# A change to a kernel

A Trainium2 kernel in raw Bass for eight cores. Each change is traced through the code before it is run; then its result is given, and at the end why.

## The inputs

From the reference program:

~~~python
kernel_name = 'mk_xattn_seq_d2_seqx_r8_c8a5bd'
~~~

The reference program's inputs, by name, type and shape, before any split over the cores:

~~~text
x: float32 [16, 56, 128]
ctx_768: float32 [16, 1500, 96]
mask_BxS_bf0: bool [16, 56]
mask_BxS2_bf0: bool [16, 1500]
L0_xattn_ln1_g: float32 [128]
L0_xattn_ln1_b: float32 [128]
L0_xattn_ln2_g: float32 [128]
L0_xattn_ln2_b: float32 [128]
L0_xattn_ln3_g: float32 [128]
L0_xattn_ln3_b: float32 [128]
L0_xattn_sa_wq: float32 [128, 1024]
L0_xattn_sa_wk: float32 [128, 1024]
L0_xattn_sa_wv: float32 [128, 1024]
L0_xattn_sa_wo: float32 [1024, 128]
L0_xattn_sa_bo: float32 [128]
L0_xattn_ca_wq: float32 [128, 1024]
L0_xattn_ca_wk: float32 [96, 1024]
L0_xattn_ca_wv: float32 [96, 1024]
L0_xattn_ca_wo: float32 [1024, 128]
L0_xattn_ca_bo: float32 [128]
L0_xattn_ff_w1: float32 [128, 1024]
L0_xattn_ff_b1: float32 [1024]
L0_xattn_ff_w2: float32 [512, 128]
L0_xattn_ff_b2: float32 [128]
L1_xattn_ln1_w: float32 [128]
L1_xattn_ln1_b: float32 [128]
L1_xattn_qkv_w: float32 [128, 384]
L1_xattn_qkv_b: float32 [384]
L1_xattn_proj_w: float32 [128, 128]
L1_xattn_proj_b: float32 [128]
L1_xattn_ln2_w: float32 [128]
L1_xattn_ln2_b: float32 [128]
L1_xattn_q_w: float32 [128, 128]
L1_xattn_q_b: float32 [128]
L1_xattn_k_w: float32 [96, 128]
L1_xattn_k_b: float32 [128]
L1_xattn_v_w: float32 [96, 128]
L1_xattn_v_b: float32 [128]
L1_xattn_out_w: float32 [128, 128]
L1_xattn_out_b: float32 [128]
L1_xattn_ln3_w: float32 [128]
L1_xattn_ln3_b: float32 [128]
L1_xattn_mlp1_w: float32 [128, 512]
L1_xattn_mlp1_b: float32 [512]
L1_xattn_mlp2_w: float32 [512, 128]
L1_xattn_mlp2_b: float32 [128]
~~~

## The kernel

This version passes the check below. Parts that the changes do not touch are left out, as marked.

~~~python
from contextlib import ExitStack
import numpy as np
import concourse.bass as bass
from concourse import mybir
F32 = mybir.dt.float32
F32R = mybir.dt.float32r
U8 = mybir.dt.uint8
ALU = mybir.AluOpType
ACT = mybir.ActivationFunctionType
AX = mybir.AxisListType
CORES = 8
B, S, T = 2, 56, 1500
D, C, H = 128, 96, 16
DH0, DH1 = 64, 8
PAIRS = H // 2
SLOT = 64
FF = 512
FB = FF // D
HS = PAIRS * S
UNITS = 2 * B
KP = 125
NC = T // KP
BLK = 500
KPAD, WPAD = 128, 112
NB = T // BLK
PB = BLK // KP
# ... lines 27 to 33 stand in the diff
EPS = 1e-5
PENALTY = -(2.0 ** 100)
FLOOR = 2.0 ** 99
MAX_AT = {12: (1, 1, 1, 1, 2, 1, 1, 2, 1, 1, 0, 0), 9: (1, 1, 1, 1, 1, 1, 1, 1, 1, 0, 0, 0)}
LN_CLOCK, PAIR_CLOCK = 8, 2
# ... lines 39 to 57 stand in the diff
HEADS_BANKS = (5, 7, 0, 1)
PICK_BANKS = (1, 0)
# ... lines 60 to 65 left out
def maxima(layer, u):
    first, end = TILES[layer][u]
    return (end - first) * NB
def pieces(layer, u):
    return sum(maxima(layer, k) + 1 for k in range(u))
FIRST = {
# ... lines 72 to 74 left out
    "ca": {"q": 2, "qc": UNITS, "qhi": UNITS, "qf": UNITS, "qlo": UNITS, "piece": pieces(0, UNITS),
           "free": pieces(0, UNITS), "neg": UNITS, "s": NC * UNITS, "p": NC * UNITS, "ph": NC * UNITS,
           "pv": NC * UNITS, "pl": (NC - len(BY_POOL)) * UNITS, "pl_pool": len(BY_POOL) * UNITS, "o": UNITS,
           "heads": GROUPS, "inv": GROUPS, "on": GROUPS, "oT": GROUPS, "aT": GROUPS - 1,
           "qs": 0, "qb": 0, "qr": 0},
# ... lines 80 to 87 stand in the diff
        "L1_xattn_mlp2_b"]
def program(nc, a, out):
# ... lines 90 to 96 left out
    def sem(name):
        name = run_of(name)[0]
        if name not in sems:
            sems[name] = ctx.enter_context(nc.semaphore(name.replace(".", "_")))
        return sems[name]
    def upto(name, value):
        shared, run = run_of(name)
        stage, _, what = shared.partition(".")
        return sem(name), value + run * FIRST.get(stage, {}).get(what, 1)
    with ctx:
        def sb(name, shape, dt=F32):
            return ctx.enter_context(nc.sbuf_tensor(name, shape, dt))
        ps = ctx.enter_context(nc.psum_tensor("ps", [128, 8, 512], F32))
# ... lines 110 to 112 left out
        ones = sb("ones", [128, 1])
# ... lines 114 to 116 left out
        var, rstd = sb("var", [128, 1]), sb("rstd", [128, 1])
        norm, hT = sb("norm", [128, D]), sb("hT", [D, 128])
# ... lines 119 to 132 stand in the diff
        k_bd = sb("k_bd", [128, B, PAIRS, 2, S])
        v_bd1 = sb("v_bd1", [128, B, PAIRS, 2, DH1])
        probs = sb("probs", [128, H, SLOT])
        pT_s = sb("pT_s", [128, PAIRS, 128])
        heads = sb("heads", [128, H, DH0])
        heads1 = sb("heads1", [128, H, DH1])
# ... lines 139 to 158 stand in the diff
        gate = sb("gate", [D, FB, 128])
        idle = sb("idle", [128, 128])
        warm = sb("warm", [128, 1])
        with ExitStack() as start:
# ... lines 163 to 166 left out
            sa_wq, sa_wk, sa_wv, ca_wq = (early(n, [D, H * DH0]) for n in ("sa_wq", "sa_wk", "sa_wv", "ca_wq"))
            sa_wo, ca_wkT = early("sa_wo", [128, PAIRS, D]), early("ca_wkT", [128, PAIRS, C])
# ... lines 169 to 177 stand in the diff
            at += k
        def v(i, name, k=0):
            return col[f"L{i}_xattn_{name}"][:, k:k + 1]
        def batch(t, b):
            return t[:, b * SLOT:(b + 1) * SLOT]
        def half(par):
            return slice(par * SLOT, (par + 1) * SLOT)
        def tokens(bank_cols):
            return bank_cols.rearrange("p (n b s) -> p b n s", b=B, s=SLOT)[:, :, :, 0:S]
        def load(sp):
# ... lines 188 to 199 left out
            sp.dma_start(full[:, :], a["full"]).then_inc(sem("layer1_in"), 16)
            sp.dma_start(low_rows[:, :], a["low_rows"]).then_inc(sem("layer1_in"), 16)
# ... lines 202 to 215 left out
        def keep_clock_pe(pe, bank, times):
            for _ in range(times):
                pe.matmul(ps[:, bank, 0:128], idle[:, :], idle[:, :], start=True, stop=True)
        def ln_dve(dve, n, g, b_, bank=7, meanwhile=(), src=None):
# ... lines 220 to 242 left out
        def ln_pe(pe, n, bank=7):
# ... lines 244 to 367 left out
            act.copy(c_hi[b][:, k * BLK:(k + 1) * BLK], ps[0:CA, CTX_BANKS[b][k], 0:BLK]).then_inc(sem("c_hi"), 1)
# ... lines 369 to 371 left out
                              c_hi[b][0:C, k * BLK:(k + 1) * BLK].bitcast(F32), ALU.subtract).then_inc(sem("c_lo"), 1)
# ... lines 373 to 387 left out
        def tile(layer, u, t):
            w = TILE[layer]
            b = u % B
            return q_hi[0:C, 2 * b:2 * b + 2, :, :].rearrange("p e h s -> p (e h s)")[:, t * w:(t + 1) * w]
# ... lines 392 to 434 left out
        def shift_pe(pe, layer, u):
# ... lines 436 to 438 left out
            for i, (t, rows_, to) in enumerate(shift_parts(layer, u)):
                bank = g % 2 if u > 0 or i < 2 else 1 - g % 2
# ... lines 441 to 444 left out
        def shift_dve(dve, layer, u):
            n, g = f"ca{layer}", pieces(layer, u) + maxima(layer, u)
            dve.wait_ge(*upto(n + ".piece", g + 1))
            width = 2 * TILE[layer] if u == 0 else HS
            dve.tensor_copy(shift_row(layer, u)[:, 0:width], ps[0:1, g % 2, 0:width]).then_inc(sem(n + ".free"), 1)
        def shift_row(layer, u):
            return unit(q_hi[ONE:ONE + 1], u, 1)
        def first_shift_act(act, layer):
            n, width = f"ca{layer}", 2 * TILE[layer]
# ... lines 454 to 456 left out
        def scores_first_pe(pe, layer, u, c):
# ... lines 458 to 460 left out
            b, keys = u % B, slice(c * KP, (c + 1) * KP)
            dst = ps[0:KP, 2 + g % 3, 0:HS]
            pe.matmul(dst, c_hi[b][0:C, keys], unit(q_lo, u, C), start=True, stop=False)
            pe.matmul(dst, c_lo[b][:, keys], unit(q_hi, u, C), start=False, stop=False)
        def scores_shifted_pe(pe, layer, u, c):
            n, g = f"ca{layer}", NC * u + c
            b, keys = u % B, slice(c * KP, (c + 1) * KP)
            pe.matmul(ps[0:KP, 2 + g % 3, 0:HS], c_hi[b][0:ONE + 1, keys], unit(q_hi, u, ONE + 1), start=False, stop=True
                      ).then_inc(sem(n + ".s"), 1)
        def exp_chunk_act(act, layer, g, scale):
            n = f"ca{layer}"
            act.wait_ge(*upto(n + ".s", g + 1))
# ... lines 473 to 485 stand in the diff
        def low(eng, g, signal):
            eng.wait_ge(*upto("ca0.ph", g + 1))
            eng.tensor_tensor(p_lo[g % DEPTH][:, :], pT[g % DEPTH][:, :], p_hi[g % DEPTH][:, :].bitcast(F32), ALU.subtract
                              ).then_inc(sem("ca0" + signal), 1)
        def lows_before(g, by_pool):
            return sum((k % NC in BY_POOL) == by_pool for k in range(g + 1))
        def values_pe(pe, g):
# ... lines 493 to 500 left out
            if c == 0 and u == UNITS - 1:
                pe.wait_ge(*upto("ca0.on", 2))
            high, lows = p_hi[g % DEPTH], p_lo[g % DEPTH]
            dst = ps[0:ONE + 1, 6 + u % 2, 0:HS]
            pe.matmul(dst, cv_hi[b][:, c, :], high[:, :], start=(c == 0), stop=False)
# ... lines 506 to 534 stand in the diff
            pe.wait_ge(*upto("ca0.o", B * (j // 2 + 1)))
# ... lines 536 to 541 left out
            mm.then_inc(sem("ca0.heads"), 1)
        def heads0_cross_dve(dve, j):
            of = slice(j * GH, (j + 1) * GH)
            dve.wait_ge(*upto("ca0.heads", j + 1))
            dve.reciprocal(den[:, of], of_group(j)[:, :, DH0]).then_inc(sem("ca0.inv"), 1)
# ... lines 547 to 571 stand in the diff
                mm = pe.transpose(ps[:, TURN_BANKS[j], (m % 4) * 128:(m % 4 + 1) * 128],
                                  heads[:, 2 * m:2 * m + 2, :].rearrange("p r d -> p (r d)"), ident[:, :])
            mm.then_inc(sem("ca0.oT"), 1)
        def headsT_out(copy, eng, j, groups):
            eng.wait_ge(*upto("ca0.oT", j + groups))
            at = 2 * j % 4 * 128
            copy(aT[:, 2 * j:2 * (j + groups), :].rearrange("p m k -> p (m k)"),
                 ps[:, TURN_BANKS[j], at:at + groups * 256]).then_inc(sem("ca0.aT"), 1)
# ... lines 580 to 589 left out
        def project_cross1_pe(pe):
            keep_clock_pe(pe, 4, 4)
            pe.wait_ge(*upto("ca1.on", 2))
# ... lines 593 to 601 left out
        def maxima_at(layer, u, c):
            at = MAX_AT[maxima(layer, u)]
            return range(sum(at[:c]), sum(at[:c + 1]))
        def cross0_pe(pe):
            n, layer = "ca0", 0
            pe.wait_ge(*upto("ca0.qf", UNITS))
            for g in range(NC * UNITS):
# ... lines 609 to 615 left out
                if c == 0:
                    pe.wait_ge(*upto(n + ".free", pieces(layer, u + 1)))
# ... lines 618 to 640 left out
            keep_clock_pe(pe, 6, 1)
            headsT_pe(pe, 3)
# ... lines 643 to 664 stand in the diff
            pe.wait_ge(*upto("ca0.qlo", queries_before(0, 0)))
# ... lines 666 to 668 left out
        def cross0_act(act):
            for g in range(NC * UNITS):
# ... lines 671 to 691 stand in the diff
                if u + 1 < UNITS:
# ... lines 693 to 703 left out
            for j in (2, 3):
# ... lines 705 to 718 stand in the diff
            for g in range(NC * UNITS):
# ... lines 720 to 728 left out
        def context_queries0_pe(pe, k):
            if k == 0:
                pe.wait_ge(*upto("ca_wk_in", 16))
            if k in (1, 2):
                pe.wait_ge(*upto("c_lo", NB + k + 1))
# ... lines 734 to 740 left out
        def first_maxima0_pe(pe):
            context_queries0_pe(pe, 0)
            context_queries0_pe(pe, 1)
            pe.wait_ge(*upto("c_lo", NB + 1))
            for k in range(MAXIMA // 2):
                pe.wait_ge(*upto("ca0.qhi", (1, 2, 2, 3)[(2 * k + 1) // NB]))
# ... lines 747 to 756 left out
                if k not in (1, 2, 3):
                    keep_clock_pe(pe, 5, PAIR_CLOCK)
# ... lines 759 to 817 stand in the diff
                                  ).then_inc(sem("ca1.free"), 1)
        def first_pair1_pe(pe, k):
            if k >= 2:
                pe.wait_ge(*upto("ca1.free", 2 * k - 2))
# ... lines 822 to 896 stand in the diff
            act.wait_ge(*upto("layer1_in", LAYER1))
            act.copy(k_wr[:, 0, :, :], k_w[:, :, :]).then_inc(sem("keys.w_hi"), 1)
        def keys_weights_pool(pool):
            pool.wait_ge(*upto("keys.w_hi", 1))
            pool.tensor_tensor(k_wr[:, 1, :, :], k_w[:, :, :], k_wr[:, 0, :, :].bitcast(F32), ALU.subtract
# ... lines 902 to 924 stand in the diff
            b, k = i // NB, i % NB
            for j in chunks:
                keys = slice((PB * k + j) * KP, (PB * k + j + 1) * KP)
                dst = ps[0:KP, VALUE_BANKS[i], j * D:(j + 1) * D]
                pe.matmul(dst, c_hi[b][0:ONE + 1, keys].bitcast(F32), v_w[:, :], start=True, stop=False)
                mm = pe.matmul(dst, c_lo[b][:, keys].bitcast(F32), v_w[0:C, :], start=False, stop=True)
            if chunks[-1] == PB - 1:
                mm.then_inc(sem("vals.T"), 1)
        def values_act(act, i):
            b, k = i // NB, i % NB
            act.wait_ge(*upto("vals.T", i + 1))
            dst = vals[:, b, PB * k:PB * (k + 1), :, :].rearrange("p c g d -> p (c g) d")
            src = ps[0:KP, VALUE_BANKS[i], :].rearrange("p (n d) -> p n d", d=PAIR_DIMS)
            act.copy(dst[:, :, 0:PAIR_DIMS], src).then_inc(sem("vals.done"), 1)
        def values_rest_pool(pool):
            pool.wait_ge(*upto("ca0.qc", UNITS))
            flat = vals[:, :, :, :, :].rearrange("p b c g d -> p (b c g) d")
            pool.memset(flat[:, :, PAIR_DIMS + 1:TILE_COLS], 0.0).then_inc(sem("vals.ones"), 1)
            pool.memset(flat[:, :, PAIR_DIMS], 1.0).then_inc(sem("vals.ones"), 1)
        def query_blocks0(eng, copy, j, par, signal):
            eng.wait_ge(*upto("ca0.q", j + 1))
            src = ps[half(par), 6 + j, :].rearrange("p (m b s) -> p m b s", b=B, s=SLOT)[:, :, :, 0:S]
            copy(q_bd0[half(par), 4 * j:4 * j + 4, par, :, :], src).then_inc(sem(signal), 1)
        def group(t, k):
            return t[0:C, k // 2::2, 4 * (k % 2):4 * (k % 2) + 4, :]
        def split_queries0_act(act, k):
            act.wait_ge(*upto("ca0.qc", k + 1))
            src = ps[0:C, 2 + k, 0:HS].rearrange("p (h b s) -> p b h s", b=B, s=S)
# ... lines 953 to 1004 left out
        scale0, scale1 = DH0 ** -0.5, DH1 ** -0.5
# ... lines 1006 to 1077 left out
        def constants_pool(pool, late):
            if not late:
                pool.memset(idle[:, :], 0.0).then_inc(sem("idle"), 1)
                pool.memset(ones[:, :], 1.0).then_inc(sem("ones"), 1)
# ... lines 1082 to 1088 left out
            pool.memset(n4[:, :, :], 0.0).then_inc(sem("n4_zero"), 1)
            pool.memset(o_sb[:, :, :, :], 1.0).then_inc(sem("o_ones"), 1)
# ... lines 1091 to 1097 left out
        def _(pool):
# ... lines 1099 to 1111 left out
                split_queries0_pool(pool, k)
            rows_lo_pool(pool, 1)
# ... lines 1114 to 1119 stand in the diff
            for i in range(3):
                keys_pool(pool, i)
            ln_pool(pool, "ln3")
            biased_pool(pool, "sa1", 3, 3)
            for i in (3, 4):
                keys_pool(pool, i)
            for i in range(5, 8):
# ... lines 1127 to 1136 stand in the diff
        def _(act):
            load_small(act)
            act.wait_ge(*upto("ones", 1))
            act.activation(warm[:, :], ones[:, :], ACT.Exp).then_inc(sem("warm"), 1)
# ... lines 1141 to 1172 left out
            act.activation(warm[:, :], ones[:, :], ACT.Gelu).then_inc(sem("warm"), 1)
# ... lines 1174 to 1178 left out
            act.activation(warm[:, :], ones[:, :], ACT.Exp).then_inc(sem("warm"), 1)
# ... lines 1180 to 1183 left out
            keys_act(act, 5)
            exp_act(act, "sa1", 0, scale1)
# ... lines 1186 to 1201 stand in the diff
            ff_act(act, 1)
        @block.vector
        def _(dve):
            dve.memset(k_bd[:, :, :, :, :], 0.0).then_inc(sem("k_zero"), 1)
# ... lines 1206 to 1258 left out
        def _(pe):
# ... lines 1260 to 1289 left out
            pe.wait_ge(*upto("keys.f", 2))
            ln_pe(pe, "ln2", 6)
            values_chunk_pe(pe, 0, (2, 3))
            pe.wait_ge(*upto("ln2.hT", 1))
# ... lines 1294 to 1299 left out
            pe.wait_ge(*upto("ln3.hT", 1))
# ... lines 1301 to 1306 left out
            pe.wait_ge(*upto("keys.f", 6))
            keys_pe(pe, 7)
            values1_pe(pe)
# ... lines 1310 to 1323 stand in the diff
            ln_pe(pe, "ln5")
            keep_clock_pe(pe, 6, 1)
            pe.wait_ge(*upto("ln5.hT", 1))
            ff_pe(pe, 1)
def laid_out(inputs):
    def w(name):
        return np.ascontiguousarray(inputs[name])
    def blocks(m):
        return np.ascontiguousarray(m.reshape(-1, 128, m.shape[1]).transpose(1, 0, 2))
    f32 = np.float32
    def of_heads(m, bias):
# ... lines 1335 to 1342 stand in the diff
    for t in range(GROUPS):
        for r in range(2):
            for d in range(DH1):
                pick[t, DH1 * r + d, r, t, d] = 1.0
            pick[t, PAIR_DIMS, r, t, DH1] = 1.0
# ... lines 1348 to 1371 stand in the diff
        "cols": np.concatenate([q_b.reshape(2, D).T if n == "q_b_rows" else w(n).reshape(k, D).T
                                for n, k in COLS], axis=1),
# ... lines 1374 to 1408 left out
~~~

## The check

Each version is built for the chip and then run in the instruction-level simulator with its race detector on. The run must end, and the outputs must be finite and agree with the reference within bounds. A version can fail by a data race, a semaphore race, a deadlock, NaN or inf, wrong values, a read of memory that it has not written, or a refusal by the build. The simulator fills memory that was never written with NaN and refuses most reads of bytes that still belong to an earlier tile.

## Change 1, to the kernel above

~~~diff
--- before.py
+++ after.py
@@ -27,7 +27,7 @@
 QT = 2 * S
 TILE = (128, QT)
 BATCH_TILES = 2 * HS // TILE[0]
-TILES = (((0, 4), (0, 4), (4, BATCH_TILES), (4, BATCH_TILES)), ((0, 4),) * UNITS)
+TILES = (((0, 4), (0, 4), (4, BATCH_TILES), (4, BATCH_TILES)), ((0, 6), (0, 6), (0, 4)))
 MAXIMA = 4 * NB
 ONE, QKB, MASK = 96, 97, 98
 CA = MASK + 1
@@ -39,19 +39,24 @@
 AHEAD = 3
 LAG = 3
 DEPTH = LAG + 1
-PAIR_DEPTH = 3
 TILE_COLS, PAIR_DIMS = 32, 2 * DH1
 BY_POOL = (1, 3, 5, 7, 9)
 NEG_AT, ROW_AT, SHIFT_AT = 9, 10, 11
-OUT_AT, PAIR_OUT_AT = 3, 2
-LAST_PAIR = NC - 2
+OUT_AT = 3
 HEADS_AT = (NC * B + 4, NC * B + 5)
-PICKS_AT, LAST_PICKS_AT = NC * (B + 1) + 2, NC * (B + 1) + 8
 TURN_AT, TURNED_AT = 8, 9
-SCORE_BANKS = (2, 4)
-TILE_HEADS = 4
+PARTS = B + 1
+ROW_TILES, TILE_ROWS = 4, 32
+TILE_HEADS = (3, 3, 2)
+PART_AT = (0, 2 * 3 * S, 4 * 3 * S, 4 * 3 * S + 4 * S)
+MASK_ROW = 25
+STEP_CHUNKS = 3
+STEPS = NC // STEP_CHUNKS
+SCORE_BANK = 2
+VALUE_SUMS = (6, 7, 6)
+PICKS_AT = 2 * STEPS + 2
 FIRST_BANKS = (0, 6)
-KEY_BANKS = (3, 6, 4, 4, 5, 5, 4, 5, 2, 6, 3, 5)
+KEY_BANKS = (3, 6, 4, 4, 5, 5, 4, 5, 2)
 VALUE_BANKS = (7, 3, 1, 4, 3, 5)
 GROUPS = 4
 GH = H // GROUPS
@@ -80,8 +85,8 @@
     "ff": {"h": 2 * FB, "g": FB, "u": FB, "x": 0},
 }
 COLW = sum(k for _, k in COLS)
-FULL = (("qkv_w", 3 * D), ("proj_w", D), ("out_w", D), ("hmask", H), ("hmask2", TILE_HEADS), ("causal", S),
-        ("v_pick", 2 * GROUPS * (DH1 + 1)), ("q_w", 2 * D))
+FULL = (("qkv_w", 3 * D), ("proj_w", D), ("out_w", D), ("hmask", H), ("hmask6", 6), ("causal", S),
+        ("v_pick", 2 * GROUPS * (DH1 + 1)), ("v_pick2", 2 * 2 * (DH1 + 1)), ("q_w", 2 * D))
 FULL_AT = tuple((name, sum(k for _, k in FULL[:i]), k) for i, (name, k) in enumerate(FULL))
 FULL_WIDTH = sum(k for _, k in FULL)
 ROWS = ["L0_xattn_sa_bo", "L0_xattn_ca_bo", "L0_xattn_ff_b2", "L1_xattn_proj_b", "L1_xattn_out_b",
@@ -119,14 +124,14 @@
         ca_wo = sb("ca_wo", [128, PAIRS, D])
         ca_wv = sb("ca_wv", [WPAD, H, DH0 + 1])
         w1, w2 = sb("w1", [D, 2 * FF]), sb("w2", [D, FB, D])
-        full, low_rows = sb("full", [128, FULL_WIDTH]), sb("low_rows", [WPAD, 3 * D])
+        full, low_rows = sb("full", [128, FULL_WIDTH]), sb("low_rows", [WPAD, 4 * D])
         in_full = {name: full[:, at:at + k] for name, at, k in FULL_AT}
         qkv_w, proj_w, out_w = in_full["qkv_w"], in_full["proj_w"], in_full["out_w"]
-        hmask, hmask2, causal = in_full["hmask"], in_full["hmask2"], in_full["causal"]
-        v_pick = in_full["v_pick"].rearrange("p (r d) -> p r d", r=2)
+        hmask, hmask6, causal = in_full["hmask"], in_full["hmask6"], in_full["causal"]
+        v_pick, v_pick2 = (in_full[n].rearrange("p (r d) -> p r d", r=2) for n in ("v_pick", "v_pick2"))
         q_w = in_full["q_w"].rearrange("p (e d) -> p e d", e=2)
         v_w = low_rows[0:ONE + 1, 0:D]
-        k_w = low_rows[0:CA, D:3 * D].rearrange("p (e d) -> p e d", e=2)
+        k_w = low_rows[0:CA, D:4 * D].rearrange("p (e d) -> p e d", e=3)
         m1, m2 = sb("m1", [D, FF]), sb("m2", [D, FB, D])
         qT = sb("qT", [128, PAIRS, 128])
         aT = qT
@@ -139,20 +144,18 @@
         hmax, den = sb("hmax", [128, H]), sb("den", [128, H])
         mask_s, mask_k = sb("mask_s", [128, S], U8), sb("mask_k", [KPAD, B, NC], U8)
         pen_s = sb("pen_s", [128, S])
-        k_wr = sb("k_wr", [CA, 2, 2, D], F32R)
+        k_wr = sb("k_wr", [CA, 2, 3, D], F32R)
         ctxa = [sb(f"ctxa{b}", [128, NC, CA]) for b in range(B)]
         c_hi = [sb(f"c_hi{b}", [CA, T], F32R) for b in range(B)]
         c_lo = [sb(f"c_lo{b}", [C, T], F32R) for b in range(B)]
         q_bd = sb("q_bd", [128, PAIRS * 2 * B * S])
         q_bd0 = q_bd[:, :].rearrange("p (m r b s) -> p m r b s", m=PAIRS, r=2, b=B)
-        q_rows = q_bd[:, :].rearrange("p (t u h s) -> p t u h s", t=2, u=UNITS, h=TILE_HEADS)
-        q_base, q_full = q_rows[:, 0], q_rows[:, 1]
-        q_r = sb("q_r", [128, UNITS, TILE_HEADS, S], F32R)
-        n4 = sb("n4", [128, 2, 128])
+        q_base, q_full = q_bd[:, 0:PART_AT[3]], q_bd[:, PART_AT[3]:2 * PART_AT[3]]
+        q_r = sb("q_r", [128, PART_AT[3]], F32R)
+        n4 = sb("n4", [128, 3, 128])
         pmax, nmax = sb("pmax", [128, B, BATCH_TILES, NB + 1]), sb("nmax", [128, B, BATCH_TILES])
-        flat_k = k_bd[:, :, :, :, :].rearrange("p b m r s -> p (b m r s)")
-        pT_pair = [sb(f"pT{i}", [KP, 2 * HS])[:, :] for i in range(DEPTH // 2)] + [flat_k[0:KP, 0:2 * HS]]
-        pT = [pT_pair[i // 2][:, i % 2 * HS:(i % 2 + 1) * HS] for i in range(DEPTH)]
+        pT0 = sb("pT0", [KP, STEP_CHUNKS * 12 * S])
+        pT = [pT0[:, i * HS:(i + 1) * HS] for i in range(DEPTH)]
         p_hi = [sb(f"p_hi{i}", [KP, HS], F32R) for i in range(DEPTH)]
         p_lo = [sb(f"p_lo{i}", [KP, HS], F32R) for i in range(DEPTH)]
         o_sb = sb("o_sb", [128, H, B, SLOT])
@@ -169,9 +172,11 @@
             v_bd = early("v_bd", [128, B, PAIRS, 2, DH0])
             q_f = early("q_f", [C, UNITS, PAIRS, S])
             q_hi, q_lo = (early(n, [ONE + 1, UNITS, PAIRS, S], F32R) for n in ("q_hi", "q_lo"))
-        k_t = sb("k_t", [128, UNITS, T])
+        k_t = sb("k_t", [128, PARTS, T])
+        sb("beside_values", [128, 2 * NC * (ONE + 1) * 2 - PARTS * T])
         vals = sb("vals", [KP, B, NC, PAIRS, TILE_COLS])
-        k_r = sb("k_r", [128, UNITS, T], F32R)
+        k_r = sb("k_r", [128, PARTS, T], F32R)
+        pT_step = [pT0[:, :], sb("pT1", [KP, STEP_CHUNKS * 12 * S])[:, :]]
         col, at = {}, 0
         for name, k in COLS:
             col[name] = cols[:, at:at + k]
@@ -473,13 +478,15 @@
             if g >= DEPTH:
                 act.wait_ge(*upto("ca0.pv", g - DEPTH + 1))
             act.activation(pT[g % DEPTH], ps[0:KP, 2 + g % 3, 0:HS], ACT.Exp, scale=scale).then_inc(sem(n + ".p"), 1)
-        def exp_pair_act(act, p):
+        def exp_step_act(act, p):
+            u = p // STEPS
+            cols_ = STEP_CHUNKS * TILE_HEADS[u] * S
             act.wait_ge(*upto("ca1.s", p + 1))
-            if p >= PAIR_DEPTH:
-                act.wait_ge(*upto("ca1.pv", p - PAIR_DEPTH + 1))
-            act.activation(pT_pair[p % PAIR_DEPTH].rearrange("p (j x) -> p j x", j=2),
-                           ps[0:KP, SCORE_BANKS[p % 2]:SCORE_BANKS[p % 2] + 2, 0:HS], ACT.Exp, scale=scale1
-                           ).then_inc(sem("ca1.p"), 1)
+            if p >= 2:
+                act.wait_ge(*upto("ca1.pv", p - 1))
+            act.activation(pT_step[p % 2][:, 0:ROW_TILES * cols_].rearrange("p (k r x) -> p r k x", k=STEP_CHUNKS, r=ROW_TILES),
+                           ps[0:KP, SCORE_BANK:SCORE_BANK + ROW_TILES, 0:cols_].rearrange("p r (k x) -> p r k x", k=STEP_CHUNKS),
+                           ACT.Exp, scale=scale1).then_inc(sem("ca1.p"), 1)
         def high_act(act, g):
             act.wait_ge(*upto("ca0.p", g + 1))
             act.copy(p_hi[g % DEPTH][:, :], pT[g % DEPTH][:, :]).then_inc(sem("ca0.ph"), 1)
@@ -506,29 +513,51 @@
             pe.matmul(dst, cv_lo[b][:, c, :], high[:, :], start=False, stop=False)
             pe.matmul(dst, cv_hi[b][:, c, :], lows[:, :], start=False, stop=(c == NC - 1)
                       ).then_inc(sem("ca0.pv"), 1)
-        def value_pair_pe(pe, n):
-            u, c = 2 * n // NC, 2 * n % NC + 1
+        def value_pe(pe, bank, t, at, b, c, pair, probs_, first):
+            return pe.matmul(ps[TILE_COLS * t:TILE_COLS * (t + 1), bank, at:at + QT], vals[:, b, c, pair, :], probs_,
+                             start=first, stop=(c >= NC - 2))
+        def value_step_pe(pe, n):
+            u, first = n // STEPS, n % STEPS * STEP_CHUNKS
+            chunks, bank = range(first, first + STEP_CHUNKS), VALUE_SUMS[u]
+            pe.wait_ge(*upto("ca1.p", n + 1))
+            if u < B:
+                pe.wait_ge(*upto("vals.done", NB * u + chunks[-1] // PB + 1))
+            if n == 0:
+                pe.wait_ge(*upto("vals.ones", 2))
+            if n == 2 * STEPS:
+                pe.wait_ge(*upto("ca1.o", 1))
+            def probs_of(c, pair):
+                at = ((c - first) * (6, 6, 4)[u] + pair) * QT
+                return pT_step[n % 2][:, at:at + QT]
+            for c in chunks:
+                for t in range(4):
+                    if u < B:
+                        mm = value_pe(pe, bank, t, 0, u, c, t, probs_of(c, t), c == 0)
+                    else:
+                        mm = value_pe(pe, bank, t, 0, t // 2, c, 6 + t % 2, probs_of(c, t), c == 0)
+            if u < B:
+                for c in chunks:
+                    for i in range(2):
+                        mm = value_pe(pe, bank, 2 * (c % 2) + i, QT, u, c, 4 + i, probs_of(c, 4 + i), False)
+            mm.then_inc(sem("ca1.pv"), 1)
+        def output_act(act, u):
             e, b = u // B, u % B
-            pe.wait_ge(*upto("ca1.p", n + 1))
-            if c % PB == 1 and u < B:
-                pe.wait_ge(*upto("vals.done", NB * u + c // PB + 1))
-            if c == 1 and u == 0:
-                pe.wait_ge(*upto("vals.ones", 2))
-            if c == 1 and u >= 2:
-                pe.wait_ge(*upto("ca1.o", u - 1))
-            for k in (c - 1, c):
-                for t in range(GROUPS):
-                    at = (t // 2 * 2 + (k + 1 - c)) * 2 * QT + t % 2 * QT
-                    mm = pe.matmul(ps[TILE_COLS * t:TILE_COLS * (t + 1), 6 + u % 2, 0:QT],
-                                   vals[:, b, k, GROUPS * e + t, :], pT_pair[n % PAIR_DEPTH][:, at:at + QT],
-                                   start=(k == 0), stop=(k == NC - 1))
-            mm.then_inc(sem("ca1.pv"), 1)
-        def output_act(act, layer, u):
-            n, e, b = f"ca{layer}", u // B, u % B
-            act.wait_ge(*upto(n + ".pv", (NC, NC // 2)[layer] * (u + 1)))
-            k, heads_ = ((ONE + 1, PAIRS), (128, 2))[layer]
-            act.copy(o_sb[0:k, 8 * e:8 * e + heads_, b, 0:S],
-                     ps[0:k, 6 + u % 2, 0:heads_ * S].rearrange("p (h s) -> p h s", s=S)).then_inc(sem(n + ".o"), 1)
+            act.wait_ge(*upto("ca0.pv", NC * (u + 1)))
+            act.copy(o_sb[0:ONE + 1, 8 * e:8 * e + PAIRS, b, 0:S],
+                     ps[0:ONE + 1, 6 + u % 2, 0:HS].rearrange("p (h s) -> p h s", s=S)).then_inc(sem("ca0.o"), 1)
+        def output1_act(act, u):
+            act.wait_ge(*upto("ca1.pv", STEPS * (u + 1)))
+            if u < B:
+                act.copy(o_sb[:, 0:4, u, 0:S], ps[:, VALUE_SUMS[u], 0:2 * QT].rearrange("p (h s) -> p h s", s=S)
+                         ).then_inc(sem("ca1.o"), 1)
+                return
+            act.wait_ge(*upto("o_zero", 1))
+            for b in range(B):
+                act.copy(o_sb[half(b), 4:6, b, 0:S], ps[half(b), VALUE_SUMS[u], 0:QT].rearrange("p (h s) -> p h s", s=S)
+                         ).then_inc(sem("ca1.o"), 1)
+        def output_zeros_pool(pool):
+            pool.wait_ge(*upto("ca0.heads", 2))
+            pool.memset(o_sb[:, 4:6, :, 0:S], 0.0).then_inc(sem("o_zero"), 1)
         def of_group(j):
             return ps[:, HEADS_BANKS[j], 0:GH * (DH0 + 1)].rearrange("p (h d) -> p h d", h=GH)
         def heads0_cross_pe(pe, j):
@@ -547,25 +576,26 @@
             dve.wait_ge(*upto("ca0.inv", j + 1))
             dve.tensor_tensor(heads[:, of, :], of_group(j)[:, :, 0:DH0],
                               den[:, of].unsqueeze(2).broadcast_to([128, GH, DH0]), ALU.mult).then_inc(sem("ca0.on"), 1)
-        PICK = GROUPS * (DH1 + 1)
-        def pick_pe(pe, e, b):
-            rows_, of = (slice(0, 128), slice(0, B)) if b is None else (half(b), slice(b, b + 1))
-            pe.wait_ge(*upto("ca1.o", B * e + (B if b is None else b + 1)))
+        def pick_pe(pe, e):
+            pe.wait_ge(*upto("ca1.o", (2, 4)[e]))
+            width = (GROUPS + 2, 2)[e] * (DH1 + 1)
             for r in range(2):
-                mm = pe.matmul(ps[rows_, PICK_BANKS[e], r * PICK:(r + 1) * PICK],
-                               o_sb[:, 8 * e + r, of, :].rearrange("p b s -> p (b s)"), v_pick[:, r, :],
-                               start=True, stop=True)
-            if b is None or b == B - 1:
-                mm.then_inc(sem("ca1.heads"), 1)
+                at = r * width
+                for slot, pick in (((r, v_pick), (2 + r, v_pick2)), ((4 + r, v_pick2),))[e]:
+                    k = pick.shape[2]
+                    mm = pe.matmul(ps[:, PICK_BANKS[e], at:at + k], o_sb[:, slot, :, :].rearrange("p b s -> p (b s)"),
+                                   pick[:, r, :], start=True, stop=True)
+                    at += k
+            mm.then_inc(sem("ca1.heads"), 1)
         def picked_dve(dve, e):
-            of = slice(8 * e, 8 * e + 8)
-            src = ps[:, PICK_BANKS[e], 0:2 * PICK].rearrange("p (r t d) -> p r t d", r=2, t=GROUPS)
+            of, pairs = (slice(0, 12), slice(12, 16))[e], (6, 2)[e]
+            src = ps[:, PICK_BANKS[e], 0:2 * pairs * (DH1 + 1)].rearrange("p (r t d) -> p r t d", r=2, t=pairs)
             inv = den[:, of].rearrange("p (r t) -> p r t", r=2)
             dve.wait_ge(*upto("ca1.heads", e + 1))
             dve.reciprocal(inv, src[:, :, :, DH1]).then_inc(sem("ca1.inv"), 1)
             dve.wait_ge(*upto("ca1.inv", e + 1))
             dve.tensor_tensor(heads1[:, of, :].rearrange("p (t r) d -> p r t d", r=2), src[:, :, :, 0:DH1],
-                              inv.unsqueeze(3).broadcast_to([128, 2, GROUPS, DH1]), ALU.mult).then_inc(sem("ca1.on"), 1)
+                              inv.unsqueeze(3).broadcast_to([128, 2, pairs, DH1]), ALU.mult).then_inc(sem("ca1.on"), 1)
         def headsT_pe(pe, j):
             pe.wait_ge(*upto("ca0.on", max(j, 1) + 1))
             for m in (2 * j, 2 * j + 1):
@@ -643,22 +673,20 @@
             project_cross0_pe(pe, (4, 5), 2)
             project_cross0_pe(pe, (6, 7), 3)
         def cross1_pe(pe):
-            for p in range(NC * UNITS // 2):
-                u, c = 2 * p // NC, 2 * p % NC
-                if p >= 2:
-                    value_pair_pe(pe, p - 2)
-                scores1_pair_pe(pe, p)
-                if u + 1 < UNITS and c == LAST_PAIR:
+            for p in range(PARTS * STEPS):
+                u, s = p // STEPS, p % STEPS
+                scores1_step_pe(pe, p)
+                maxima1_pair_pe(pe, slots_at(p)[0])
+                if p >= 1:
+                    value_step_pe(pe, p - 1)
+                maxima1_pair_pe(pe, slots_at(p)[1])
+                if s == STEPS - 1 and u + 1 < PARTS:
                     shift1_pe(pe, u + 1)
-                maxima1_pair_pe(pe, p + 1)
-                if 2 * p == PICKS_AT:
-                    pick_pe(pe, 0, None)
-                if 2 * p == LAST_PICKS_AT:
-                    pick_pe(pe, 1, 0)
-            value_pair_pe(pe, NC * UNITS // 2 - 2)
-            value_pair_pe(pe, NC * UNITS // 2 - 1)
+                if p == PICKS_AT:
+                    pick_pe(pe, 0)
+            value_step_pe(pe, PARTS * STEPS - 1)
             keep_clock_pe(pe, 3, 4)
-            pick_pe(pe, 1, 1)
+            pick_pe(pe, 1)
             project_cross1_pe(pe)
         def first_scores_pe(pe, layer, c):
             pe.wait_ge(*upto("ca0.qf", c + 1))
@@ -671,21 +699,20 @@
                 u, c = g // NC, g % NC
                 exp_chunk_act(act, 0, g, scale0)
                 if u > 0 and c == OUT_AT:
-                    output_act(act, 0, u - 1)
+                    output_act(act, u - 1)
                 high_act(act, g)
                 if u == B and c == TURNED_AT:
                     headsT_out(act.copy, act, 0, 2)
-            output_act(act, 0, UNITS - 1)
+            output_act(act, UNITS - 1)
             keys_act(act, 0)
             headsT_out(act.copy, act, 2, 1)
             headsT_out(act.copy, act, 3, 1)
         def cross1_act(act):
-            for p in range(NC * UNITS // 2):
-                u, c = 2 * p // NC, 2 * p % NC
-                exp_pair_act(act, p)
-                if u > 0 and c == PAIR_OUT_AT:
-                    output_act(act, 1, u - 1)
-            output_act(act, 1, UNITS - 1)
+            for p in range(PARTS * STEPS):
+                exp_step_act(act, p)
+                if p > 0 and p % STEPS == 0:
+                    output1_act(act, p // STEPS - 1)
+            output1_act(act, PARTS - 1)
         def cross0_dve(dve):
             for g in range(NC * UNITS):
                 u, c = g // NC, g % NC
@@ -705,14 +732,14 @@
                 heads0_cross_dve(dve, j)
         def cross1_dve(dve):
             maxima1_pair_dve(dve, 0)
-            for p in range(NC * UNITS // 2):
-                u, c = 2 * p // NC, 2 * p % NC
-                if u + 1 < UNITS and c == LAST_PAIR:
+            for p in range(PARTS * STEPS):
+                u, s = p // STEPS, p % STEPS
+                for slot in slots_at(p):
+                    maxima1_pair_dve(dve, slot)
+                if s == STEPS - 1 and u + 1 < PARTS:
                     negated1_dve(dve, u + 1)
                     shift1_dve(dve, u + 1)
-                maxima1_pair_dve(dve, p + 1)
-                if 2 * p == PICKS_AT:
-                    picked_dve(dve, 0)
+            picked_dve(dve, 0)
             picked_dve(dve, 1)
             headsT1_dve(dve)
         def cross_pool(pool):
@@ -759,59 +786,72 @@
             shift_pe(pe, 0, 0)
             keep_clock_pe(pe, 5, PAIR_CLOCK)
         def query1_pe(pe):
-            for e in range(2):
-                mm = pe.matmul(ps[:, 7, e * 128:(e + 1) * 128], q_w[:, e, :], hT[:, :], start=True, stop=True)
+            pe.matmul(ps[:, 7, 0:128], q_w[:, 0, :], hT[:, :], start=True, stop=True).then_inc(sem("ca1.q"), 1)
+            for b in range(B):
+                mm = pe.matmul(ps[half(b), 7, 128:128 + SLOT], q_w[:, 1, half(b)], batch(hT, b), start=True, stop=True)
             mm.then_inc(sem("ca1.q"), 1)
-        def of_tokens(b):
-            return slice(b * SLOT, b * SLOT + S)
-        def spread(t):
-            return t.unsqueeze(1).broadcast_to([128, TILE_HEADS, S])
-        def head_rows():
-            return hmask2[:, :].unsqueeze(2).broadcast_to([128, TILE_HEADS, S])
+        def part(t, u):
+            return t[:, PART_AT[u]:PART_AT[u + 1]]
+        def of_part(t, u):
+            return part(t, u).rearrange("p (t h s) -> p t h s", t=2, s=S)
+        def spread(t, heads_):
+            return t.unsqueeze(1).unsqueeze(1).broadcast_to([128, 2, heads_, S])
+        def head_rows(heads_):
+            return hmask6[:, :].rearrange("p (t h) -> p t h", t=2)[:, :, 0:heads_].unsqueeze(3).broadcast_to(
+                [128, 2, heads_, S])
         def first_query1_dve(dve):
             dve.wait_ge(*upto("ca1.q", 1))
-            dve.scalar_tensor_tensor(q_r[:, 0, :, :], spread(ps[:, 7, of_tokens(0)]), col["q_b_rows"][:, 0:1],
-                                     head_rows(), ALU.add, ALU.mult).then_inc(sem("ca1.qr"), 1)
+            rounded = part(q_r, 0).rearrange("p (h s) -> p h s", s=S)
+            for of in (slice(0, 2), slice(2, 6)):
+                n = of.stop - of.start
+                dve.scalar_tensor_tensor(rounded[:, of, :], ps[:, 7, 0:S].unsqueeze(1).broadcast_to([128, n, S]),
+                                         col["q_b_rows"][:, 0:1],
+                                         hmask6[:, of].unsqueeze(2).broadcast_to([128, n, S]), ALU.add, ALU.mult
+                                         ).then_inc(sem("ca1.qr"), 1)
         def query1_act(act):
-            act.wait_ge(*upto("ca1.qr", 1))
-            for e in range(2):
-                act.activation(qT[:, 1 + e, :], ps[:, 7, e * 128:(e + 1) * 128], ACT.Identity,
+            act.wait_ge(*upto("ca1.qr", 2))
+            act.wait_ge(*upto("ca1.q", 2))
+            for e, width in ((0, 128), (1, SLOT)):
+                act.activation(qT[:, 1 + e, 0:width], ps[:, 7, e * 128:e * 128 + width], ACT.Identity,
                                bias=col["q_b_rows"][:, e:e + 1]).then_inc(sem("ca1.qs"), 1)
         def query_rows_pool(pool, u):
             e, b = u // B, u % B
             pool.wait_ge(*upto("ca1.qs", e + 1))
-            pool.tensor_tensor(q_base[:, u, :, :], spread(qT[:, 1 + e, of_tokens(b)]), head_rows(), ALU.mult
-                               ).then_inc(sem("ca1.qb"), 1)
+            pool.tensor_tensor(of_part(q_base, u), spread(qT[:, 1 + e, b * SLOT:b * SLOT + S], TILE_HEADS[u]),
+                               head_rows(TILE_HEADS[u]), ALU.mult).then_inc(sem("ca1.qb"), 1)
         def rounded_query1_act(act, u):
             act.wait_ge(*upto("ca1.qb", u + 1))
-            act.copy(q_r[:, u, :, :], q_base[:, u, :, :]).then_inc(sem("ca1.qr"), 1)
-        def row_tile(t, j, u):
-            return t[half(j), u, :, :].rearrange("p h s -> p (h s)")
-        def piece1(i):
+            act.copy(part(q_r, u), part(q_base, u)).then_inc(sem("ca1.qr"), 1)
+        def piece1(u, i):
             j, pair, k = i % 2, i // 2 // NB, i // 2 % NB
-            return j, pair, k, 2 * j + pair
+            return j, pair, k, TILE_HEADS[u] * j + pair
         def maximum1_pe(pe, u, i, bank):
-            j, pair, k, t = piece1(i)
-            pe.matmul(ps[0:QT, bank, 0:BLK], row_tile(q_r, j, u)[:, pair * QT:(pair + 1) * QT],
+            j, pair, k, t = piece1(u, i)
+            pe.matmul(ps[0:QT, bank, 0:BLK], part(q_r, u)[half(j), pair * QT:(pair + 1) * QT],
                       k_r[half(j), u, k * BLK:(k + 1) * BLK], start=True, stop=True).then_inc(sem("ca1.piece"), 1)
+        SLOTS = (maxima(1, 1) + maxima(1, 2)) // 2
+        SLOTS_AT = ((1, 2), (3, 4), (5, 6), (7, 8), (9, 10), (11, 12), (13, None), (14, None))
+        def slots_at(p):
+            return SLOTS_AT[p] if p < len(SLOTS_AT) else (None, None)
         def pair1(slot):
-            for i in (2 * slot, 2 * slot + 1):
-                yield 1 + i // MAXIMA, i % MAXIMA
+            u, first = (1, 0) if slot < maxima(1, 1) // 2 else (2, maxima(1, 1) // 2)
+            for i in (2 * (slot - first), 2 * (slot - first) + 1):
+                yield u, i
         def maxima1_pair_pe(pe, slot):
-            if slot >= (UNITS - 1) * MAXIMA // 2:
+            if slot is None:
                 return
             for u, i in pair1(slot):
                 g = pieces(1, u) + i
                 if i == 0:
-                    pe.wait_ge(*upto("ca1.qr", u + 1))
+                    pe.wait_ge(*upto("ca1.qr", u + 2))
                     pe.wait_ge(*upto("keys.r", NB * (u + 1)))
                 pe.wait_ge(*upto("ca1.free", g - 1))
                 maximum1_pe(pe, u, i, g % 2)
         def maxima1_pair_dve(dve, slot):
-            if slot >= (UNITS - 1) * MAXIMA // 2:
+            if slot is None:
                 return
             for u, i in pair1(slot):
-                j, pair, k, t = piece1(i)
+                j, pair, k, t = piece1(u, i)
                 g = pieces(1, u) + i
                 dve.wait_ge(*upto("ca1.piece", g + 1))
                 dve.tensor_reduce(pmax[0:QT, u % B, t, k:k + 1], ps[0:QT, g % 2, 0:BLK], AX.X, ALU.max
@@ -822,75 +862,74 @@
             for i in (2 * k, 2 * k + 1):
                 maximum1_pe(pe, 0, i, FIRST_BANKS[k % 2] + i % 2)
         def first_maxima1_dve(dve):
-            for k in range(MAXIMA // 2):
+            for k in range(maxima(1, 0) // 2):
                 bank = FIRST_BANKS[k % 2]
-                j, pair, block_, t = piece1(2 * k)
+                j, pair, block_, t = piece1(0, 2 * k)
                 dve.wait_ge(*upto("ca1.piece", 2 * k + 2))
-                dve.tensor_reduce(pmax[0:QT, 0, t:t + 3:2, block_], ps[0:QT, bank:bank + 2, 0:BLK], AX.X, ALU.max
+                dve.tensor_reduce(pmax[0:QT, 0, t:t + 4:3, block_], ps[0:QT, bank:bank + 2, 0:BLK], AX.X, ALU.max
                                   ).then_inc(sem("ca1.free"), 2)
         def negated1_dve(dve, u):
-            dve.wait_ge(*upto("ca1.free", pieces(1, u) + MAXIMA))
+            n = TILE_HEADS[u]
+            dve.wait_ge(*upto("ca1.free", pieces(1, u) + maxima(1, u)))
             if u > 0:
                 dve.wait_ge(*upto("ca1.piece", pieces(1, u)))
             else:
                 dve.wait_ge(*upto("floors", 1))
                 dve.wait_ge(*upto("n4_zero", 1))
-            dve.tensor_reduce(n4[0:QT, :, :].rearrange("p i (j z) -> p j i z", j=2)[:, :, :, 0],
-                              pmax[0:QT, u % B, 0:4, 0:NB + 1].rearrange("p (j i) k -> p j i k", j=2),
-                              AX.X, ALU.max, negate=True).then_inc(sem("ca1.neg"), 1)
+            to = n4[0:QT, 0:n, :].rearrange("p i (j t z) -> p t j i z", j=2, t=2)
+            for t in range(2):
+                dve.tensor_reduce(to[:, t, :, :, 0],
+                                  pmax[0:QT, u % B, 0:2 * n, 0:NB + 1].rearrange("p (j i) k -> p j i k", j=2),
+                                  AX.X, ALU.max, negate=True).then_inc(sem("ca1.neg"), 1)
         def shift1_pe(pe, u):
-            g = pieces(1, u) + MAXIMA
-            pe.wait_ge(*upto("ca1.neg", u + 1))
+            g = pieces(1, u) + maxima(1, u)
+            pe.wait_ge(*upto("ca1.neg", 2 * u + 2))
             pe.wait_ge(*upto("ca1.free", g - 1))
-            for pair in range(2):
+            for pair in range(TILE_HEADS[u]):
                 mm = pe.matmul(ps[:, g % 2, pair * QT:(pair + 1) * QT], n4[0:QT, pair, :], ident[0:QT, 0:QT],
                                start=True, stop=True)
             mm.then_inc(sem("ca1.piece"), 1)
         def shift1_dve(dve, u):
-            g = pieces(1, u) + MAXIMA
+            g = pieces(1, u) + maxima(1, u)
             dve.wait_ge(*upto("ca1.piece", g + 1))
             dve.wait_ge(*upto("ca1.qb", u + 1))
-            dve.tensor_tensor(q_full[:, u, :, :].rearrange("p h s -> p (h s)"), ps[:, g % 2, 0:2 * QT],
-                              q_base[:, u, :, :].rearrange("p h s -> p (h s)"), ALU.add).then_inc(sem("ca1.free"), 1)
-        def scores1_pair_pe(pe, p):
-            u, c = 2 * p // NC, 2 * p % NC
+            dve.tensor_tensor(part(q_full, u), ps[:, g % 2, 0:TILE_HEADS[u] * QT], part(q_base, u), ALU.add
+                              ).then_inc(sem("ca1.free"), 1)
+        def row_tile(r):
+            return slice(TILE_ROWS * r, TILE_ROWS * (r + 1))
+        def scores1_step_pe(pe, p):
+            u, c = p // STEPS, p % STEPS * STEP_CHUNKS
+            width = TILE_HEADS[u] * S
             if c == 0:
                 pe.wait_ge(*upto("keys.f", NB * (u + 1)))
                 pe.wait_ge(*upto("ca1.free", pieces(1, u + 1)))
-            if p < 2:
-                pe.wait_ge(*upto("vals.done", UNITS + 1 + p))
+            if p == 0:
+                pe.wait_ge(*upto("vals.done", 2 * NB))
             else:
-                pe.wait_ge(*upto("ca1.p", p - 1))
-            for k in range(2):
+                pe.wait_ge(*upto("ca1.p", p))
+            for k in range(STEP_CHUNKS):
                 keys = slice((c + k) * KP, (c + k + 1) * KP)
-                for j in range(2):
-                    mm = pe.matmul(ps[0:KP, SCORE_BANKS[p % 2] + j, k * 2 * QT:(k + 1) * 2 * QT],
-                                   k_t[half(j), u, keys], row_tile(q_full, j, u), start=True, stop=True)
+                for r in range(ROW_TILES):
+                    mm = pe.matmul(ps[0:KP, SCORE_BANK + r, k * width:(k + 1) * width], k_t[row_tile(r), u, keys],
+                                   part(q_full, u)[row_tile(r), r % 2 * width:(r % 2 + 1) * width],
+                                   start=True, stop=True)
             mm.then_inc(sem("ca1.s"), 1)
         def first_maxima1_pe(pe):
-            values_chunk_pe(pe, 3, (2, 3))
             pe.wait_ge(*upto("ca1.qr", 1))
             pe.wait_ge(*upto("keys.r", NB))
             pe.wait_ge(*upto("vals.done", 3))
-            for k in range(MAXIMA // 2):
+            for k in range(maxima(1, 0) // 2):
                 if k == 1:
                     pe.wait_ge(*upto("ca1.qs", 2))
-                    pe.wait_ge(*upto("keys.f", 10))
+                    pe.wait_ge(*upto("ca1.qr", 2))
+                    pe.wait_ge(*upto("keys.f", 9))
                 first_pair1_pe(pe, k)
                 if k == 0:
-                    keys_pe(pe, 11)
-                elif k == 1:
-                    pe.wait_ge(*upto("keys.f", 11))
-                    values_chunk_pe(pe, 4, (0, 1))
-                elif k == 2:
-                    values_chunk_pe(pe, 4, (2, 3))
-                elif k == 3:
-                    pe.wait_ge(*upto("keys.f", 12))
-                    values_chunk_pe(pe, 5, (0, 1))
-                elif k == 4:
-                    values_chunk_pe(pe, 5, (2, 3))
+                    values_chunk_pe(pe, 3, (3,))
+                elif k < 5:
+                    values_chunk_pe(pe, 4, (k - 1,))
                 else:
-                    keep_clock_pe(pe, 2, 3 * PAIR_CLOCK)
+                    values_chunk_pe(pe, 5, (k - 5,))
             shift1_pe(pe, 0)
             maxima1_pair_pe(pe, 0)
         def keys_weights_act(act):
@@ -902,23 +941,25 @@
                                ).then_inc(sem("keys.w_lo"), 1)
         def key_block(i):
             u, k = i // NB, i % NB
-            return u, u // B, u % B, slice(k * BLK, (k + 1) * BLK)
+            return u, slice(k * BLK, (k + 1) * BLK)
         def keys_pe(pe, i):
-            u, e, b, at = key_block(i)
+            u, at = key_block(i)
             if i == 0:
                 pe.wait_ge(*upto("keys.w_hi", 1))
                 pe.wait_ge(*upto("keys.w_lo", 1))
+            parts = ((u, 0),) if u < B else ((0, 1), (1, 2))
             dst = ps[:, KEY_BANKS[i], 0:BLK]
-            pe.matmul(dst, k_wr[0:C, 0, e, :], c_lo[b][:, at], start=True, stop=False)
-            pe.matmul(dst, k_wr[:, 1, e, :], c_hi[b][:, at], start=False, stop=False)
-            pe.matmul(dst, k_wr[:, 0, e, :], c_hi[b][:, at], start=False, stop=True
-                      ).then_inc(sem("keys.T"), 1)
+            for b, e in parts:
+                pe.matmul(dst, k_wr[0:C, 0, e, :], c_lo[b][:, at], start=(e < 2), stop=False)
+                pe.matmul(dst, k_wr[:, 1, e, :], c_hi[b][:, at], start=False, stop=False)
+                mm = pe.matmul(dst, k_wr[:, 0, e, :], c_hi[b][:, at], start=False, stop=(e != 1))
+            mm.then_inc(sem("keys.T"), 1)
         def keys_act(act, i):
-            u, e, b, at = key_block(i)
+            u, at = key_block(i)
             act.wait_ge(*upto("keys.T", i + 1))
             act.copy(k_t[:, u, at], ps[:, KEY_BANKS[i], 0:BLK]).then_inc(sem("keys.f"), 1)
         def keys_pool(pool, i):
-            u, e, b, at = key_block(i)
+            u, at = key_block(i)
             pool.wait_ge(*upto("keys.f", i + 1))
             pool.tensor_copy(k_r[:, u, at], k_t[:, u, at]).then_inc(sem("keys.r"), 1)
         def values_chunk_pe(pe, i, chunks):
@@ -1114,6 +1155,7 @@
             keys_weights_pool(pool)
             values_rest_pool(pool)
             cross_pool(pool)
+            output_zeros_pool(pool)
             penalties_pool(pool)
             ln_pool(pool, "ln2")
             biased_pool(pool, "ff0", 2, 2)
@@ -1127,10 +1169,9 @@
                 keys_pool(pool, i)
             ln_pool(pool, "ln4")
             biased_pool(pool, "ca1", 4, 4)
-            for u in range(UNITS):
+            for u in range(PARTS):
                 query_rows_pool(pool, u)
-            for i in range(8, UNITS * NB):
-                keys_pool(pool, i)
+            keys_pool(pool, 8)
             ln_pool(pool, "ln5")
             biased_pool(pool, "ff1", 5, 5)
         @block.scalar
@@ -1186,16 +1227,15 @@
             exp_act(act, "sa1", 1, scale1)
             for j in range(2):
                 probsT_act(act, "sa1", j)
-            for i in range(6, 11):
+            for i in range(6, 9):
                 keys_act(act, i)
             values_act(act, 2)
             query1_act(act)
             values_act(act, 3)
-            keys_act(act, 11)
-            values_act(act, 4)
-            for u in range(1, UNITS):
+            for u in range(1, PARTS):
                 rounded_query1_act(act, u)
-            values_act(act, 5)
+            for i in (4, 5):
+                values_act(act, i)
             cross1_act(act)
             act.wait_ge(*upto("warm", 3))
             act.activation(warm[:, :], ones[:, :], ACT.Gelu).then_inc(sem("warm"), 1)
@@ -1310,14 +1350,12 @@
             keys_pe(pe, 8)
             pe.wait_ge(*upto("keys.f", 8))
             project1_pe(pe)
-            for i in (9, 10):
-                keys_pe(pe, i)
-            values_chunk_pe(pe, 2, (0, 1))
+            values_chunk_pe(pe, 2, (0, 1, 2, 3))
             ln_pe(pe, "ln4")
-            values_chunk_pe(pe, 2, (2, 3))
+            values_chunk_pe(pe, 3, (0, 1))
             pe.wait_ge(*upto("ln4.hT", 1))
             query1_pe(pe)
-            values_chunk_pe(pe, 3, (0, 1))
+            values_chunk_pe(pe, 3, (2,))
             first_maxima1_pe(pe)
             cross1_pe(pe)
             keep_clock_pe(pe, 6, LN_CLOCK)
@@ -1335,8 +1373,10 @@
         m = np.concatenate([m, bias[None]]).reshape(ONE + 1, H, -1)
         return np.concatenate([m, np.tile(np.eye(ONE + 1, dtype=f32)[:, None, ONE:], (1, H, 1))], axis=2)
     def in_rows(m):
-        m = m.reshape(-1, 2, 2, SLOT // 2)
-        return np.pad(m, ((0, 0), (0, 0), (0, 0), (1, SLOT // 2 - 1)))
+        m = m.reshape(-1, H, DH1)
+        threes = m[:, 0:12].reshape(-1, 4, 3 * DH1)
+        twos = np.tile(m[:, 12:16].reshape(-1, 2, 2 * DH1), (1, B, 1))
+        return np.stack([np.pad(t, ((0, 0), (0, 0), (1, TILE_ROWS - 1 - t.shape[2]))) for t in (threes, twos)], axis=1)
     def flat(m):
         return m.reshape(len(m), 2, D)
     pick = np.zeros((GROUPS, TILE_COLS, 2, GROUPS, DH1 + 1), f32)
@@ -1348,24 +1388,30 @@
     k_w = in_rows(np.concatenate([w("L1_xattn_k_w"), np.zeros((1, D), f32), w("L1_xattn_k_b")[None],
                                   np.zeros((1, D), f32)]))
     k_w[ONE, :, :, 0] = 1.0
-    k_w[MASK, :, :, SLOT // 2 + 1] = 1.0
+    k_w[MASK, :, :, MASK_ROW] = 1.0
     q_b = in_rows(w("L1_xattn_q_b")[None])
-    q_b[0, :, :, SLOT // 2 + 1] = 1.0
-    head_rows = np.zeros((2, SLOT, TILE_HEADS), f32)
-    for r in range(TILE_HEADS):
-        head_rows[:, 1 + DH1 * r:1 + DH1 * (r + 1), r] = 1.0
-    head_rows[:, SLOT // 2 + 1, :] = 1.0
+    q_b[0, :, :, MASK_ROW] = 1.0
+    head_rows = np.zeros((ROW_TILES, TILE_ROWS, 2, 3), f32)
+    for t in range(ROW_TILES):
+        for r in range(3):
+            head_rows[t, 1 + DH1 * r:1 + DH1 * (r + 1), t % 2, r] = 1.0
+        head_rows[t, MASK_ROW, t % 2, :] = 1.0
+    pick2 = np.zeros((GROUPS, TILE_COLS, 2, 2, DH1 + 1), f32)
+    for t in range(GROUPS):
+        pick2[t, :, :, t % 2, :] = pick[t, :, :, t, :]
     full = {
         "qkv_w": w("L1_xattn_qkv_w"), "proj_w": w("L1_xattn_proj_w"), "out_w": w("L1_xattn_out_w"),
         "hmask": np.kron(np.eye(H, dtype=f32), np.ones((DH1, 1), f32)),
-        "hmask2": head_rows,
+        "hmask6": head_rows,
         "causal": np.tile(np.pad(np.triu(np.ones((S, S), f32), 1), ((0, SLOT - S), (0, 0))), (B, 1)),
-        "v_pick": pick, "q_w": flat(in_rows(w("L1_xattn_q_w"))),
+        "v_pick": pick, "v_pick2": pick2, "q_w": flat(in_rows(w("L1_xattn_q_w"))),
     }
     v_w = np.concatenate([w("L1_xattn_v_w"), w("L1_xattn_v_b")[None]])
-    low_rows = np.zeros((WPAD, 3 * D), f32)
+    low_rows = np.zeros((WPAD, 4 * D), f32)
     low_rows[0:ONE + 1, 0:D] = v_w
-    low_rows[0:CA, D:3 * D] = k_w.reshape(CA, 2 * D)
+    low_rows[0:CA, D:2 * D] = k_w[:, 0].reshape(CA, D)
+    for b in range(B):
+        low_rows[0:CA, (2 + b) * D + SLOT * b:(2 + b) * D + SLOT * (b + 1)] = k_w[:, 1, 2 * b:2 * b + 2].reshape(CA, SLOT)
     ca_wv = of_heads(w("L0_xattn_ca_wv"), np.zeros(H * DH0, f32))
     shared = {
         "ident": np.eye(128, dtype=f32),
~~~

### Trace

1. The diff, in order:
- `TILES[1]` becomes three parts with 6, 6 and 4 tiles; constants follow (`PARTS`, `STEPS`, `PART_AT`, `VALUE_SUMS`, nine `KEY_BANKS`).
- `hmask6` and `v_pick2` inputs; `low_rows`, `k_wr`, `n4` wider.
- `q_base`/`q_full`/`q_r` relaid; `pT0`/`pT1` replace pair buffers; `k_t`, `k_r` have three parts; `beside_values` added.
- Exp, values and outputs work in steps of three chunks; `o_zero` semaphore; picks split 6/2.
- `cross1_*` loops; `slots_at`.
- `query1_pe` in two signals; first query in two DVE instructions; maxima, negation, shift and scores redone.
- Key blocks, engine orders, host layouts.

2. Sizes. `PART_AT` = (0, 336, 672, 896), and 2·896 = 1792 fills `q_bd` (8·2·2·56 = 1792). `beside_values` is 4656 − 4500 = 156 columns, positive. `k_t` drops from 24000 to 18000 bytes and `k_r` likewise; `pT0` and `pT1` take 8064 each. Growth elsewhere is small. The early allocations are partly left out, so no total can be formed.

3. Do the row tiles share a score bank? `scores1_step_pe` writes `SCORE_BANK + r`, banks 2 to 5, one per row tile. Three chunks of 168 columns make 504, inside 512. Within a tile 1 + 24 + the mask row 25 fits 32 rows. Exp p signals `ca1.p` p+1, and step p waits `("ca1.p", p)`, so reuse of the banks is ordered. Step 0 waits for `vals.done` 6, closing value banks 3, 4 and 5. No shared bank.

4. Value sums. In u=0 the four column tiles start at c=0 in bank 6, clearing the bank on each quadrant; the later `QT` columns use `start=False` and overwrite on first touch, as the Trainium skill's PSUM page describes. Even chunks of pairs 4 and 5 go to quadrants 0 and 1, odd ones to 2 and 3; `pick2` sums both. At u=2, bank 6 is reused after `ca1.o` 1, the copy of u=0. Unwritten halves of slots 4:6 come from `output_zeros_pool`, after `ca0.heads` 2 and before `o_zero` 1 is awaited. The arithmetic closes.

5. Maxima counts: 18, 18, 12, so `pieces` gives 0, 19, 38, 51. First part: nine pairs increment `free` by 2, to 18, and the shift makes 19. Slots 0 to 8 are u=1, finished at p=3 (slots 7, 8) before `shift1_pe(1)`; slots 9 to 14 are u=2, finished at p=7 before shift 2. `t:t+4:3` at t=2 gives 2 and 5, below 7. `neg` has two increments per part and the wait is 2u+2. The counts agree.

6. Keys of the third part: e=1 on batch 0 starts the group, e=2 on batch 1 continues it with `start=False`, and the last product stops. Zero columns in the host layout keep the two halves apart. `qr` reaches 2 from DVE, then 3 and 4 from ACT; `u + 2` asks for 3 and 4. Consistent.

7. Could the steps deadlock? At p=4 the PE issues value step 3 after scores 4; ACT's output 0 follows exp 4 and waits for four value steps. At p=8 the same holds for output 1; the pick at p=10 asks for `ca1.o` 2, given after exp 8. Value step 8 asks for `o` 1. No cycle.

8. Now the split query. The PE runs
`pe.matmul(ps[:, 7, 0:128], q_w[:, 0, :], hT[:, :], start=True, stop=True).then_inc(sem("ca1.q"), 1)`
and then, for b = 0 and 1, `mm = pe.matmul(ps[half(b), 7, 128:128 + SLOT], ...)`, with the second increment after the loop. So `ca1.q` reaches 1 when only the first of three matmuls into bank 7 has completed. Formerly both products preceded the single increment.

9. Who wakes at 1? `first_query1_dve` has `dve.wait_ge(*upto("ca1.q", 1))` and reads `ps[:, 7, 0:S]`, all four quadrants of bank 7, twice. Does anything make DVE await the second increment, or make PE await `ca1.qr` before the two later matmuls? Between the three matmuls there is no wait on the PE. DVE's only wait in this function is for 1, and its preceding work cannot depend on the later matmuls' signal, since `ca1.q` value 2 is awaited only by `query1_act`. Hence the PE writes columns 128:192 of bank 7 on partitions 0–63 and 64–127 with nothing ordering them against the DVE reads of the same bank and quadrants.

10. Do disjoint columns save it? The columns read are 0:56 and those written 128:192, but the Trainium skill's PSUM page states that two engines on one bank and quadrant collide even at disjoint columns, and that guarding must be by bank and quadrant, not by address. The signal's travel time might keep the accesses apart on a given run, yet that is timing and not an order.

11. The neighbours are guarded: `query1_act` waits for `qr` 2 and `q` 2, so ACT reads bank 7 after DVE and PE. `first_maxima1_pe` waits for `qs` 2 and `qr` 2 before k=1 writes banks 6 and 7. Only the PE/DVE pair is left open.

12. Weighing: layout, counts and waits elsewhere close. An open place is bank 7 in `query1_pe` against `first_query1_dve`, unordered on every schedule though not sure to coincide in time. The forecast is a PSUM bank conflict, reported as a data race; the doubt left is whether the detector judges by ordering or by actual overlap and by bank or by bytes.

Verdict before the run: it fails with a data race (chance of passing: 33 in 100).

### Result

The version failed with a data race.

~~~text
PsumBankConflict: PSUM bank conflict (core 0): DVE READ(ps) and the earlier PE WRITE(ps) both use PSUM bank 7, partitions 0-31, and nothing orders them: the earlier instruction is PE instruction #632 and engine DVE is only synchronized with PE instructions through #631.
Prior Instruction I-1999 :  PE Matmult out=[dt.float32@ps_set+3712:[[4096, 64], [1, 64]]] in=[dt.float32@hT_set:[[128, 128], [1, 64]], dt.float32@full_set+954:[[1082, 128], [1, 64]]] start_tensor_calc=True stop_tensor_calc=True tile_size=(128, 64) tile_position=(0, 0) 
Current Instruction I-973 : DVE TensorScalarPtr wait:S[ca_q]>=3 out=[dt.float32r@q_r_set:[[896, 128], [1, 112]]] in=[dt.float32@ps_set+3584:[[4096, 128], [0, 2], [1, 56]], dt.float32@cols_set+23:[[29, 128], [1, 1]], dt.float32@full_set+656:[[1082, 128], [1, 2], [0, 56]]] op0=AluOpType.add reverse0=False op1=AluOpType.mult reverse1=False apply_transpose=False is_tensor_scalar_addr=False is_scalar_tensor_tensor=True is_tensor_tensor_scan=False negate_second_output=False  update:S[ca_qr]++1
~~~

## Why change 1 failed

Another version passed the same check. Against the failing version:

~~~diff
--- before.py
+++ after.py
@@ -513,9 +513,9 @@
             pe.matmul(dst, cv_lo[b][:, c, :], high[:, :], start=False, stop=False)
             pe.matmul(dst, cv_hi[b][:, c, :], lows[:, :], start=False, stop=(c == NC - 1)
                       ).then_inc(sem("ca0.pv"), 1)
-        def value_pe(pe, bank, t, at, b, c, pair, probs_, first):
+        def value_pe(pe, bank, t, at, b, c, pair, probs_, start, stop):
             return pe.matmul(ps[TILE_COLS * t:TILE_COLS * (t + 1), bank, at:at + QT], vals[:, b, c, pair, :], probs_,
-                             start=first, stop=(c >= NC - 2))
+                             start=start, stop=stop)
         def value_step_pe(pe, n):
             u, first = n // STEPS, n % STEPS * STEP_CHUNKS
             chunks, bank = range(first, first + STEP_CHUNKS), VALUE_SUMS[u]
@@ -532,13 +532,13 @@
             for c in chunks:
                 for t in range(4):
                     if u < B:
-                        mm = value_pe(pe, bank, t, 0, u, c, t, probs_of(c, t), c == 0)
+                        mm = value_pe(pe, bank, t, 0, u, c, t, probs_of(c, t), c == 0, False)
                     else:
-                        mm = value_pe(pe, bank, t, 0, t // 2, c, 6 + t % 2, probs_of(c, t), c == 0)
+                        mm = value_pe(pe, bank, t, 0, t // 2, c, 6 + t % 2, probs_of(c, t), c == 0, c == NC - 1)
             if u < B:
                 for c in chunks:
                     for i in range(2):
-                        mm = value_pe(pe, bank, 2 * (c % 2) + i, QT, u, c, 4 + i, probs_of(c, 4 + i), False)
+                        mm = value_pe(pe, bank, 2 * (c % 2) + i, QT, u, c, 4 + i, probs_of(c, 4 + i), False, c >= NC - 2)
             mm.then_inc(sem("ca1.pv"), 1)
         def output_act(act, u):
             e, b = u // B, u % B
@@ -788,7 +788,7 @@
         def query1_pe(pe):
             pe.matmul(ps[:, 7, 0:128], q_w[:, 0, :], hT[:, :], start=True, stop=True).then_inc(sem("ca1.q"), 1)
             for b in range(B):
-                mm = pe.matmul(ps[half(b), 7, 128:128 + SLOT], q_w[:, 1, half(b)], batch(hT, b), start=True, stop=True)
+                mm = pe.matmul(ps[half(b), 6, 0:SLOT], q_w[:, 1, half(b)], batch(hT, b), start=True, stop=True)
             mm.then_inc(sem("ca1.q"), 1)
         def part(t, u):
             return t[:, PART_AT[u]:PART_AT[u + 1]]
@@ -812,7 +812,7 @@
             act.wait_ge(*upto("ca1.qr", 2))
             act.wait_ge(*upto("ca1.q", 2))
             for e, width in ((0, 128), (1, SLOT)):
-                act.activation(qT[:, 1 + e, 0:width], ps[:, 7, e * 128:e * 128 + width], ACT.Identity,
+                act.activation(qT[:, 1 + e, 0:width], ps[:, 7 - e, 0:width], ACT.Identity,
                                bias=col["q_b_rows"][:, e:e + 1]).then_inc(sem("ca1.qs"), 1)
         def query_rows_pool(pool, u):
             e, b = u // B, u % B
~~~

The message names the pair. PE instruction #632 is the `b = 0` matmul of `query1_pe`: its output offset 3712 is 7·512 + 128, matching `ps[half(b), 7, 128:128 + SLOT]`. The DVE read at 3584 (7·512) is the first instruction of `first_query1_dve`, two heads wide.

DVE waits `S[ca_q]>=3`, which is 1 plus `FIRST["ca"]["q"]` = 2. The first matmul, `ps[:, 7, 0:128]`, now carries that increment, so DVE is ordered only through #631. The two later matmuls write the same bank with no wait between them. Columns 0:56 and 128:192 are disjoint, but the PSUM page's rule, which the message applies, is guarding by bank and quadrant. In the earlier kernel both products preceded the single increment.

The repair sends the second query to `ps[half(b), 6, 0:SLOT]`, and `query1_act` reads `7 - e`. PE then no longer touches bank 7 while DVE reads it. Bank 6 is next written at `k == 1` of `first_maxima1_pe`, after `ca1.qs` 2. This cures the conflict rather than silencing the check. The diff's other edit, to the `start` and `stop` arguments of `value_pe`, touches neither instruction in the message.

On a chip, an overlap would raise `PSUM_COLLISION` and could return wrong reads, by the PSUM page; whether these short matmuls would overlap the read was not run.

The trace in hindsight. The forecast was right. Steps 8 and 9 decided it: `ca1.q` reaches its first count after one of three matmuls into bank 7, and DVE waits only for that count. Step 10 applied the bank-and-quadrant rule to disjoint columns. Step 9's claim about DVE's preceding work rested partly on left-out vector-engine lines; the message confirms it with "only synchronized with PE instructions through #631". The doubt left in step 12 is settled: the detector reports by missing order and by bank and partitions (0-31 here), not by bytes or actual overlap.

To carry over. When a change moves a semaphore increment to an earlier matmul of a group so that a reader can start sooner, list the matmuls left behind it and check whether any still writes the PSUM bank and quadrant being read, even at other columns.
